# A change to a kernel

A Trainium2 kernel in raw Bass. Each change is traced through the code before it is run; then its result is given, and at the end why.

## The inputs

From the reference program:

~~~python
kernel_name = 'mk_cond_resid_d2_seqx_r2_80887e'
_drawn_inputs = setup_inputs
def setup_inputs(seed: int=0):
    np.random.seed(seed)
    _w = jnp.asarray
    def _rec_inputs():
        import jax
        import jax.numpy as jnp
        _rk = jax.random.key(seed)
        x = 0.5 + 0.2887 * jax.random.normal(jax.random.fold_in(_rk, 1), (2, 2048, 512), jnp.float32)
        _lenS = 2048 - jax.random.randint(jax.random.fold_in(_rk, 7), (2,), 0, max(1, 2048 // 4) + 1, jnp.int32)
        _lenS2 = 2048 - jax.random.randint(jax.random.fold_in(_rk, 8), (2,), 0, max(1, 2048 // 4) + 1, jnp.int32)
        condB_zX = jax.random.uniform(jax.random.fold_in(_rk, 11), (2,), jnp.float32, 0.0, 0.983423)
        condB_zY = jax.random.uniform(jax.random.fold_in(_rk, 12), (2,), jnp.float32, 0.0, 0.979075)
        condB_zR = jax.random.uniform(jax.random.fold_in(_rk, 13), (2,), jnp.float32, 0.0, 0.9968)
        itok_B_0_2 = jax.random.randint(jax.random.fold_in(_rk, 14), (2,), 0, 3, jnp.int32)
        return (x, condB_zX, condB_zY, condB_zR, itok_B_0_2)
    x, condB_zX, condB_zY, condB_zR, itok_B_0_2 = _rec_inputs()
    def _L0_cond_setup():
        import jax, jax.numpy as jnp
        import numpy as np
        key = jax.random.key(seed)
        k1, k2, k3, k4 = jax.random.split(key, 4)
        B, H, W = (64, 512, 512)
        return {'y': jax.random.uniform(k1, (B, H, W), dtype=jnp.float32), 'zX': jax.random.uniform(k2, (B, 1), dtype=jnp.float32), 'zY': jax.random.uniform(k3, (B, 1), dtype=jnp.float32), 'zR': jax.random.uniform(k4, (B, 1), dtype=jnp.float32), 'dx': 1, 'dy': 1}
    _L0_cond_all = _L0_cond_setup()
    _L0_cond_in = {k: v for k, v in _L0_cond_all.items() if k in ()}
    del _L0_cond_all
    def _L1_cond_setup():
        import jax, jax.numpy as jnp
        import numpy as np
        NEG_INF = -1e+30
        key = jax.random.key(seed)
        k1, k2, k3, k4, k5 = jax.random.split(key, 5)
        B, S, D, A = (16, 512, 512, 128)
        hidden = jax.random.normal(k1, (B, S, D), dtype=jnp.float32)
        W1 = jax.random.normal(k2, (D, A), dtype=jnp.float32) / np.sqrt(D)
        b1 = jax.random.normal(k3, (A,), dtype=jnp.float32) * 0.01
        v = jax.random.normal(k4, (A,), dtype=jnp.float32) / np.sqrt(A)
        prompt_type_ids = jax.random.randint(k5, (B,), 0, 3, dtype=jnp.int32)
        return {'hidden': hidden, 'W1': W1, 'b1': b1, 'v': v, 'prompt_type_ids': prompt_type_ids}
    _L1_cond_all = _L1_cond_setup()
    _L1_cond_in = {k: v for k, v in _L1_cond_all.items() if k in ('W1', 'b1', 'v')}
    del _L1_cond_all
    return {'x': x, 'condB_zX': condB_zX, 'condB_zY': condB_zY, 'condB_zR': condB_zR, 'itok_B_0_2': itok_B_0_2, 'L1_cond_W1': _L1_cond_in['W1'], 'L1_cond_b1': _L1_cond_in['b1'], 'L1_cond_v': _L1_cond_in['v']}
def setup_inputs(seed=0):
    import zlib
    import numpy as np
    out = dict(_drawn_inputs(seed))
    spreads = {}
    factors = {}
    for name, (base, spread) in spreads.items():
        noise = np.random.default_rng([zlib.crc32(name.encode()), seed]).standard_normal(out[name].shape)
        drawn = base * np.exp(spread * noise) if base else spread * noise
        out[name] = jnp.asarray(drawn.astype(out[name].dtype))
    for name, factor in factors.items():
        out[name] = (out[name] * factor).astype(out[name].dtype)
    return out
~~~

## The kernel

This version passes the check below. Parts that the changes do not touch are left out, as marked.

~~~python
from contextlib import ExitStack
import concourse.bass as bass
from concourse import mybir
NB = 2
S = 2048
D = 512
A = 128
P = 128
DC = D // P
R = P - 2
KG = 8
GB = 4
FULL = 2 * KG
REST = S - FULL * R
HALF = P // 2
PAIRS = NB * KG + 1
LAST = NB * FULL
TILES = LAST + 1
# ... lines 19 to 21 left out
XS = 4
OS = 6
SINGLE = 28
WHOLE = 5
# ... lines 26 to 28 left out
FIRST = 1
ASIDE = (3,) + tuple(range(5, 17))
def build(nc, x, zX, zY, zR, itok, W1, b1, v, out):
# ... lines 32 to 34 left out
    with ctx:
        def sb(name, shape, dt=f32):
            return ctx.enter_context(nc.sbuf_tensor(name, shape, dt))
        def pb(name, shape):
            return ctx.enter_context(nc.psum_tensor(name, shape, f32))
        def sem(name):
            return ctx.enter_context(nc.semaphore(name))
        X1 = sb("X1", [P, TILES, D])
        xin3 = sb("xin3", [P, XS * 2 * 3 * D])
        x3 = xin3[:, :].rearrange("p (s h q d) -> p s h q d", s=XS, h=2, q=3)
        xin = x3[:, :, :, 1, :]
# ... lines 46 to 52 left out
        M4 = sb("M4", [P, 2, GB, P])
        Mz = sb("Mz", [P, P])
        ident = sb("ident", [P, P])
        offd = sb("offd", [P, P])
        tri = sb("tri", [P, 3, P])
        maskT = sb("maskT", [P, 2, P])
        triC = sb("triC", [P, 2, P])
        onesC = sb("onesC", [P, 3, P])
        scl = sb("scl", [P, 2])
        nscl = sb("nscl", [P, 2])
        bia = sb("bia", [P, 2])
        W1s = sb("W1s", [P, DC, A])
        vb = sb("vb", [A, 2])
        zrow = sb("zrow", [1, 3, NB])
# ... lines 67 to 72 stand in the diff
        cnti = sb("cnti", [P, FULL + 2], i32)
        cnt = sb("cnt", [P, FULL + 2])
        e = sb("e", [P, TILES])
        sc = sb("sc", [P, LAST])
        cs = sb("cs", [P, NB, FULL + 1])
# ... lines 78 to 101 left out
        xps = pb("xps", [P, 2, D])
        tps = pb("tps", [P, 2, D])
        U = pb("U", [P, 2, D])
        hps = pb("hps", [P, D])
        sps = pb("sps", [P, D])
# ... lines 107 to 122 stand in the diff
        s_tok = sem("s_tok")
        s_set = sem("s_set")
        s_z = sem("s_z")
        s_zlast = sem("s_zlast")
        s_cz2 = sem("s_cz2")
        s_one = sem("s_one")
        s_con = sem("s_con")
# ... lines 130 to 132 left out
        s_msk = sem("s_msk")
        s_pool = sem("s_pool")
        s_tri = sem("s_tri")
        s_vabs = sem("s_vabs")
        s_v1 = sem("s_v1")
        s_ty = sem("s_ty")
        s_bia = sem("s_bia")
        s_fast = sem("s_fast")
# ... lines 141 to 154 left out
        s_ev = sem("s_ev")
        s_T = sem("s_T")
# ... lines 157 to 169 left out
        s_f = sem("s_f")
        s_c = sem("s_c")
# ... lines 172 to 188 left out
        def turned_as(i):
            return (i + FIRST) % 2 if i < 2 else i
# ... lines 191 to 194 left out
        def place(i):
            k, b = divmod(i, GB)
            return b // 2, R * (2 * k + b % 2)
# ... lines 198 to 201 left out
        def carried(j):
            i = in_order(j)
            n, r = place(i)
            if r == R * (FULL - 1):
                return HALF * n, LAST
            return 0, i + 1 if i % 2 == 0 else i + GB - 1
        def aside(p):
            return sum(q <= p for q in ASIDE)
# ... lines 210 to 224 stand in the diff
            return 16 * sum(1 for j in range(TILES) if j // 2 % 3 == q and (j >= SINGLE or j % 2 == 0)) + (16 if LAST // 2 % 3 == q else 0)
        @block.sync
        def _(sp):
            def load(p):
                to, done = xin[:, p % XS, :, :], s_x[p % XS]
                if p >= XS:
                    q = p - XS
                    sp.wait_ge(s_lr, q + 1)
                    if q in ASIDE:
                        sp.wait_ge(s_ux, aside(q))
                        sp.wait_ge(s_ud, aside(q))
                    else:
                        sp.wait_ge(s_sq, inside(q))
                        sp.wait_ge(s_A, inside(q))
                if p == PAIRS - 1:
                    load_last()
                    return
                if p >= WHOLE:
                    n, r = place(2 * p)
# ... lines 244 to 257 stand in the diff
                for n in range(NB):
                    at = HALF * n
                    for q in range(3):
                        up = REST + 1 if q < 2 else REST
                        sp.dma_start(to[at:at + up, q, :], x[n, S - REST - 2 + q:S - REST - 2 + q + up, :]).then_inc(done, 16)
                    sp.dma_start(to[at + REST:at + REST + 1, 2, :], x[n, S - 2:S - 1, :]).then_inc(done, 16)
            def load_near():
                p = 3
                n, r = place(2 * p)
                for q in (0, 2):
                    rows_of_two = bass.AP(tensor=x.tensor, offset=(n * S + r - 2 + q) * D, ap=[[D, P], [R * D, 2], [1, D]])
                    sp.dma_start(x3[:, p, :, q, :], rows_of_two).then_inc(s_near, 16)
# ... lines 270 to 274 left out
            def store_single(j):
                src, done = outs[:, j % OS, :], s_store[j // 2 % 3]
# ... lines 277 to 292 left out
            for k in range(KG):
                j = GB * (k - 1)
                for h in range(2):
                    p = 2 * k + 2 * XS - 1 + h
                    if p < PAIRS:
                        load(p)
                    if k >= 1:
                        store(j + 2 * h)
            for j in range(SINGLE, TILES):
                store_single(j)
# ... lines 303 to 312 stand in the diff
            act.wait_ge(s_one, 1)
            nc.scalar.activation(spare[:, :], one[:, :], ACT.Exp)
# ... lines 315 to 320 stand in the diff
                for h in range(w):
                    x_there(act, p, h)
                if p >= 3:
                    act.wait_ge(s_ev, p - 2)
                nc.scalar.activation(sq[:, p % 3, 0:w, :], xin[:, p % XS, 0:w, :], ACT.Square).then_inc(s_sq, 1)
            def factor_of_x(p):
# ... lines 327 to 329 left out
                act.wait_ge(s_ev, gone(p))
# ... lines 331 to 334 left out
                nc.scalar.activation(home(p)[:, 0:w, :], xin[:, p % XS, 0:w, :], ACT.Identity,
                                     bias=cdia[:, n:n + 1], scale=nzR[:, n:n + 1]).then_inc(s_u, 1)
            def keep_x1T(i):
                k = i // GB
                b = i - GB * k
                act.wait_ge(s_T, turned_as(i) + 1)
                if k >= 2:
                    act.wait_ge(s_h, k)
                nc.scalar.activation(x1T[:, k % 2, :, b * P:(b + 1) * P],
                                     tps[:, i % 2, :].rearrange("p (c t) -> p c t", c=DC), ACT.Copy).then_inc(s_xT, 1)
            def tanh(k):
                act.wait_ge(s_h, k + 2)
                if k >= 1:
                    act.wait_ge(s_s, k)
                if k == 0:
                    act.wait_ge(s_vb, 1)
                nc.scalar.activation(hT[:, :], hps[:, :], ACT.Tanh, bias=vb[:, 1:2]).then_inc(s_hT, 1)
            def tanh_last():
                act.wait_ge(s_hz, 1)
                nc.scalar.activation(hTz[:, :], xps[:, 0, 0:P], ACT.Tanh, bias=vb[:, 1:2]).then_inc(s_hzT, 1)
            def exp(k):
                i = GB * k
                act.wait_ge(s_s, k + 1)
                if k == 0:
                    act.wait_ge(s_bia, 2)
                nc.scalar.activation(e[:, i:i + GB], hps[:, 0:GB], ACT.Exp,
                                     bias=bia[:, 0:1], scale=scl[:, 0:1]).then_inc(s_e, 1)
            def keep_scores(k):
                i = GB * k
                act.wait_ge(s_s, k + 1)
                nc.scalar.activation(sc[:, i:i + GB], hps[:, 0:GB], ACT.Copy).then_inc(s_sc, 1)
            def exp_last():
                act.wait_ge(s_s, KG + 1)
                nc.scalar.activation(e[:, LAST:TILES], sps[:, LAST:TILES], ACT.Exp,
                                     bias=bia[:, 1:2], scale=scl[:, 1:2]).then_inc(s_e, 1)
            def weights(k, which=range(GB)):
                act.wait_ge(s_e, k + 1)
                if k >= 2:
                    act.wait_ge(s_U, GB * (k - 1))
                if k == 0:
                    act.wait_ge(s_msk, 2)
                for m in which:
                    i = in_order(GB * k + m)
                    nc.scalar.activation(M4[:, k % 2, i - GB * k, :], maskT[:, 0, :], ACT.Copy, scale=e[:, i:i + 1]).then_inc(s_M, 1)
            def weights_last():
                act.wait_ge(s_e, KG + 1)
# ... lines 381 to 388 stand in the diff
                                         scale=cnt[:, 2 * k + h:2 * k + h + 1]).then_inc(s_lc, 1)
            def carry(j):
                at, to = carried(j)
                act.wait_ge(s_U, j + 1)
                act.wait_ge(s_T, to + 1)
                nc.scalar.activation(X1[at:at + 1, to, :], bank(j)[0:1, :], ACT.Copy).then_inc(s_cz, 1)
            def carry_last():
                at, to = carried(LAST - 1)
                act.wait_ge(s_U, LAST)
                act.wait_ge(s_T, to + 1)
                for cols in HALVES:
                    nc.scalar.activation(X1[at:at + 1, to, cols], bank(LAST - 1)[0:1, cols], ACT.Copy).then_inc(s_cy, 1)
            def columns():
                act.wait_ge(s_col, 1)
                nc.scalar.activation(vb[:, :], col, ACT.Copy).then_inc(s_vb, 1)
# ... lines 404 to 409 stand in the diff
                for n in range(NB):
                    half = slice(HALF * n, HALF * (n + 1))
                    nc.scalar.activation(z[half, :, 2:3], each[half, :, n:n + 1], ACT.Copy).then_inc(s_zlast, 1)
            def halves_taken():
                act.wait_ge(s_zlast, 2)
                to = cdia[:, 2:3]
                nc.scalar.activation(nzR[:, 2:3], z[:, 2, 2:3], ACT.Copy, scale=-1.0).then_inc(s_cz2, 1)
                nc.scalar.activation(to, z[:, 0, 2:3], ACT.Identity, bias=one[:, 0:1], scale=-2.0).then_inc(s_cz2, 1)
                act.wait_ge(s_cz2, 2)
                nc.scalar.activation(spare[:, :], z[:, 1, 2:3], ACT.Identity, bias=to, scale=-2.0).then_inc(s_cz2, 1)
                act.wait_ge(s_cz2, 3)
                nc.scalar.activation(to, z[:, 2, 2:3], ACT.Identity, bias=spare[:, 0:1], scale=1.0).then_inc(s_cz2, 1)
            def biases():
                act.wait_ge(s_v1, 1)
                act.wait_ge(s_nscl, 1)
                for q in range(2):
# ... lines 426 to 445 stand in the diff
                    for i in group(k + 1)[0:2]:
# ... lines 447 to 482 stand in the diff
                    carry(j + 3)
                    weights(k, (3,))
            weights_last()
            keep_scores(KG - 1)
            for j in range(GB * (KG - 1), LAST - 1):
# ... lines 488 to 490 left out
            act.dma_start(out[1, S - REST:S, :], outs[HALF + 1:HALF + REST + 1, LAST % OS, :]).then_inc(s_store[LAST // 2 % 3], 16)
            act.wait_ge(s_fast, 1)
            short = act.value_load(fasti[0:1, 0:1])
            with act.If(short == 0):
                for n in range(NB):
# ... lines 496 to 502 left out
                    for c in range(DC):
# ... lines 504 to 508 left out
                        at = HALF * n + 1
# ... lines 510 to 514 left out
        def _(pool):
            seq = [0]
            def link(ins):
                seq[0] += 1
                ins.then_inc(s_pool, 1)
                pool.wait_ge(s_pool, seq[0])
# ... lines 521 to 526 left out
            def left_right(p):
                w = len(tiles_of(p))
                src, to = xin[:, p % XS, 0:w, :], lr[:, p % 3, 0:w, :]
                for h in range(w):
                    x_there(pool, p, h)
                if p >= 3:
                    pool.wait_ge(s_ev, p - 2)
                pool.tensor_tensor(to[:, :, 0:D:D - 1], src[:, :, 1:D - 1:D - 3], src[:, :, 1:D - 1:D - 3], ALU.add)
                pool.tensor_tensor(to[:, :, 1:D - 1], src[:, :, 0:D - 2], src[:, :, 2:D], ALU.add).then_inc(s_lr, 1)
            def above_below(p):
                w = len(tiles_of(p))
                if p < WHOLE:
                    pool.wait_ge(s_near, 32)
                else:
                    x_there(pool, p, 0)
                pool.wait_ge(s_ev, p - 2)
                pool.tensor_tensor(sq[:, p % 3, 0:w, :], x3[:, p % XS, 0:w, 0, :], x3[:, p % XS, 0:w, 2, :], ALU.add).then_inc(s_ud, 1)
            def local(p):
                left_right(p)
                if p in ASIDE:
# ... lines 547 to 553 stand in the diff
            link(pool.memset(scl[0:1, 0:1], 0.0))
            link(pool.iota(cnti[:, 0:FULL], pattern=[[R, FULL]], base=0, channel_multiplier=1))
            link(pool.iota(cnti[:, FULL:FULL + 2], pattern=[[-HALF, 2]], base=FULL * R, channel_multiplier=1))
            pool.nop().then_inc(s_pat, 1)
# ... lines 558 to 561 left out
            for side in (1, -1):
                link(pool.affine_select(out=offd[:, :], in_=offd[:, :], compare_op=ALU.not_equal, fill=1.0, base=side,
                                        pattern=[[-1, P]], channel_multiplier=1))
            pool.nop().then_inc(s_con, 1)
            pool.wait_ge(s_set, 3)
# ... lines 567 to 599 stand in the diff
        def _(dve):
            vec = nc.vector
            def chain(s):
                seq = [0]
                def link(ins):
                    seq[0] += 1
                    ins.then_inc(s, 1)
                    dve.wait_ge(s, seq[0])
                return link
            link = chain(s_dve)
            glink = [chain(s) for s in s_dg]
            def settings():
# ... lines 612 to 622 left out
                vec.nop().then_inc(s_scl, 1)
                for q, (a, b) in enumerate(((1, P), (1, HALF), (HALF + 1, P))):
                    link(vec.tensor_copy(onesC[:, q, a:b], scl[:, 0:1].to_broadcast([P, b - a])))
# ... lines 626 to 641 stand in the diff
                    dve.wait_ge(s_in, 1)
                    dve.wait_ge(s_two, 1)
                    vec.scalar_tensor_tensor(out=xps[:, h, :], in0=sq[:, 0, h, :], scalar=nzR[:, 0:1], in1=xps[:, h, :],
                                             op0=ALU.mult, op1=ALU.add).then_inc(s_part, 1)
                    dve.wait_ge(s_part, 1)
                    dve.wait_ge(s_sum, 1)
                    vec.scalar_tensor_tensor(out=X1[:, h, :], in0=lr[:, 0, h, :], scalar=z[:, 0, 0:1], in1=xps[:, h, :],
                                             op0=ALU.mult, op1=ALU.add).then_inc(s_done, 1)
            def evict(p):
# ... lines 651 to 672 left out
            def decision():
                dve.wait_ge(s_v1, 1)
                dve.wait_ge(s_ty, 1)
                vec.tensor_copy(tf[:, :], tall).then_inc(s_tok, 1)
                link(vec.tensor_scalar(f[:, 0:1], tall[:, 0:1], 0.0, None, ALU.is_equal))
                link(vec.tensor_scalar(f[:, 1:2], tall[:, 1:2], 0.0, f[:, 0:1], ALU.is_equal, ALU.mult))
                vec.tensor_scalar(fasti[:, :], total, V_MAX, f[:, 1:2], ALU.is_le, ALU.mult).then_inc(s_fast, 1)
            def types():
# ... lines 681 to 684 left out
                link(vec.tensor_scalar(t[:, 2, :], t[:, 2, :], -1.0, 1.0, ALU.mult, ALU.add))
                for k, flag in enumerate((1, 0, 2)):
                    link(vec.tensor_scalar(allow[:, k, :], t[:, flag, :], -1.0, 1.0, ALU.mult, ALU.add))
                link(vec.tensor_scalar(pen[:, :, :], allow[:, :, :], BIG, -BIG, ALU.mult, ALU.add))
                link(vec.tensor_tensor(cslope[:, :], t[:, 0, :], t[:, 1, :], ALU.subtract))
# ... lines 690 to 700 stand in the diff
                    dve.wait_ge(s_L, KG)
                    count = cnt[:, 2 * k:2 * k + 2].rearrange("p (o h) -> p o h", o=1).to_broadcast([P, NB, 2])
                    vec.tensor_tensor(sps[:, LN + i:LN + i + GB].rearrange("p (n h) -> p n h", n=NB),
                                      sps[:, LC + i:LC + i + GB].rearrange("p (n h) -> p n h", n=NB), count, ALU.mult).then_inc(s_lc, 2)
                dve.wait_ge(s_lc, 2 * k + 2)
                vec.reciprocal(fac[:, i:i + GB], sps[:, LN + i:LN + i + GB]).then_inc(s_f, 1)
            def factors_last():
                dve.wait_ge(s_Lz, 1)
                vec.tensor_tensor(sps[:, LN + LAST:LN + TILES], sps[:, LC + LAST:LC + TILES], cnt[:, FULL:FULL + 1], ALU.mult).then_inc(s_lc, 1)
                dve.wait_ge(s_lc, 2 * KG + 1)
                vec.reciprocal(fac[:, LAST:TILES], sps[:, LN + LAST:LN + TILES]).then_inc(s_f, 1)
            def output(j):
# ... lines 713 to 721 left out
                vec.scalar_tensor_tensor(out=outs[:, j % OS, :], in0=bank(j), scalar=fac[:, i:i + 1], in1=X1[:, i, :],
                                         op0=ALU.mult, op1=ALU.add).then_inc(s_o, 1)
            def output_last():
                to = outs[:, LAST % OS, :]
                dve.wait_ge(s_f, KG + 1)
                dve.wait_ge(s_store[LAST // 2 % 3], 16 * (LAST // OS))
                for h, cols in enumerate(HALVES):
                    dve.wait_ge(s_Uy, h + 1)
                    vec.scalar_tensor_tensor(out=to[:, cols], in0=tps[:, h, 0:D // 2], scalar=fac[:, LAST:TILES], in1=X1[:, LAST, cols],
                                             op0=ALU.mult, op1=ALU.add).then_inc(s_o, 1)
            def middle(j):
# ... lines 733 to 738 stand in the diff
                for j in range(GB * (KG - 1), LAST):
                    output(j)
# ... lines 741 to 770 stand in the diff
                def turned(to, full, rest):
                    for h in range(2):
                        lk(vec.transpose(tb[:, :, :], full(h)))
                        for q in range(4):
                            a, b = (1 if q == 0 else 0), (31 if q == 3 else 32)
                            for c in range(4):
                                at = R * h + 32 * q + a - 1
# ... lines 778 to 786 left out
                col = sc[:, :].rearrange("p (k b) -> p k b", b=GB)
# ... lines 788 to 821 left out
                unit = one[:, 0:1].to_broadcast([P, S])
# ... lines 823 to 831 left out
                for c in range(DC):
# ... lines 833 to 856 left out
                    lk(vec.transpose(tbm[:, 0:HALF], mF[:, FULL * R:FULL * R + HALF]))
                    for q in range(4):
                        for b in range(2):
                            at = HALF * n + 32 * b
                            lk(vec.tensor_copy(natm[at:at + 32, 32 * q:32 * q + 32], tbm[32 * q:32 * q + 32, 32 * b:32 * b + 32]))
# ... lines 862 to 877 stand in the diff
            def stencil_first():
                pe.wait_ge(s_tri, 1)
                for h, s_done in ((FIRST, s_A0), (1 - FIRST, s_A)):
                    x_there(pe, 0, h)
                    mm(xps[:, h, :], tri[:, 0, :], xin[:, 0, h, :], start=True, stop=True).then_inc(s_done, 1)
            def stencil(p):
                n = kind(p)
                pe.wait_ge(s_tri, max(n + 1, 2))
                if gone(p) >= 1:
                    pe.wait_ge(s_ev, gone(p))
                for h, i in enumerate(tiles_of(p)):
                    x_there(pe, p, h)
                    last = mm(home(p)[:, h, :], tri[:, n, :], xin[:, p % XS, h, :], start=True, stop=True)
                last.then_inc(s_A, 1)
            def turn(i):
                if i == FIRST:
                    pe.wait_ge(s_ev0, 1)
                else:
# ... lines 896 to 903 stand in the diff
            def w1_product(k, part=slice(0, GB * P)):
                pe.wait_ge(s_xT, GB * k + part.stop // P)
                if k >= 1:
                    pe.wait_ge(s_sc, k)
                else:
                    pe.wait_ge(s_w, 16)
                for c in range(DC):
                    last = mm(hps[:, part], W1s[:, c, :], x1T[:, k % 2, c, part], start=(c == 0), stop=(c == DC - 1))
                last.then_inc(s_h, 1)
            def w1_last():
                pe.wait_ge(s_xT, TILES)
                pe.wait_ge(s_ev, PAIRS)
                for c in range(DC):
                    last = mm(xps[:, 0, 0:P], W1s[:, c, :], x1T[:, KG % 2, c, 0:P], start=(c == 0), stop=(c == DC - 1))
                last.then_inc(s_hz, 1)
            def scores(k):
                pe.wait_ge(s_hT, k + 1)
                for b in range(GB):
                    last = mm(hps[:, b:b + 1], hT[:, b * P:(b + 1) * P], vb[:, 0:1], start=True, stop=True)
                last.then_inc(s_s, 1)
            def scores_last():
                pe.wait_ge(s_hzT, 1)
                pe.wait_ge(s_f, KG - 1)
                pe.wait_ge(s_fast, 1)
                mm(sps[:, LAST:TILES], hTz[:, :], vb[:, 0:1], start=True, stop=True).then_inc(s_s, 1)
            def lengths(k):
                i = GB * k
                to = sps[:, LC + i:LC + i + GB]
                pe.wait_ge(s_e, KG + 1 if k == KG - 1 else k + 1)
                pe.wait_ge(s_cs, 2 * k + 2)
                if k >= 1:
                    pe.wait_ge(s_f, k)
# ... lines 936 to 941 stand in the diff
                mm(to, triC[:, 0, :], e[:, i:i + GB], start=True, stop=False)
                mm(to, onesC[:, 0, :], cs[:, :, 2 * k:2 * k + 2], start=False, stop=True).then_inc(s_L, 1)
            def lengths_last():
                to = sps[:, LC + LAST:LC + TILES]
                pe.wait_ge(s_cs, 2 * KG + 1)
                pe.wait_ge(s_f, KG)
                mm(to, triC[:, 1, :], e[:, LAST:TILES], start=True, stop=False)
                mm(to, onesC[:, 1, :], cs[:, 0, FULL:FULL + 1], start=False, stop=False)
                mm(to, onesC[:, 2, :], cs[:, 1, FULL:FULL + 1], start=False, stop=True).then_inc(s_Lz, 1)
            def pooled(j):
                i, k = in_order(j), j // GB
                pe.wait_ge(s_M, j + 1)
                if j >= 2:
# ... lines 955 to 960 stand in the diff
            def pooled_last():
                pe.wait_ge(s_M, TILES)
                pe.wait_ge(s_cz, LAST - 1)
                for h, cols in enumerate(HALVES):
                    pe.wait_ge(s_cy, h + 1)
                    mm(tps[:, h, 0:D // 2], Mz[:, :], X1[:, LAST, cols], start=True, stop=True).then_inc(s_Uy, 1)
            def warm(*widths):
                for w in widths:
# ... lines 969 to 1021 stand in the diff
            pooled_last()
_INS = ["x", "condB_zX", "condB_zY", "condB_zR", "itok_B_0_2", "L1_cond_W1", "L1_cond_b1", "L1_cond_v"]
# ... lines 1024 to 1037 left out
~~~

## The check

Each version is built for the chip and then run in the instruction-level simulator with its race detector on. The run must end, and the outputs must be finite and agree with the reference within bounds. A version can fail by a data race, a semaphore race, a deadlock, NaN or inf, wrong values, a read of memory that it has not written, or a refusal by the build. The simulator fills memory that was never written with NaN and refuses most reads of bytes that still belong to an earlier tile. The race detector takes semaphore waits and drains, with what follows from them, as order. Queue order serves between TensorE's matmuls and transposes, except in the row-tile case below; on another engine it does not order a compute instruction's write after an earlier compute instruction's read, whatever the distance. It also counts as data races, when nothing orders them, two engines on one PSUM bank and 32-partition quadrant, reads included; two matmuls from different row tiles of one tiling mode into one bank and quadrant; and two Pool instructions in which different Q7 cores both read or both write the same 16 partitions, the cores being counted from each operand's start partition. A wait on an engine's compute instruction covers its earlier compute instructions. Most reads of SBUF or PSUM bytes last written under another tensor's name are refused, padding included.

## Change 1, to the kernel above

~~~diff
--- before.py
+++ after.py
@@ -67,6 +67,7 @@
         vabs = sb("vabs", [A, 1])
         z = sb("z", [P, 3, 3])
         cdia = sb("cdia", [P, 3])
+        off = sb("off", [P, 2])
         nzR = sb("nzR", [P, 3])
         one = sb("one", [P, 1])
         spare = sb("spare", [P, 1])
@@ -107,16 +108,19 @@
         LC, LN = 64, 128
         unit = hTz[0:1, :]
         rows = M4[0:1, 1, 0:2, :]
-        minus = M4[0:1, 1, 2, :]
-        zall, col = sps[:, 256:262], tps[:, 0, 0:2]
-        dia = sps[:, 268:270]
+        zall, col = sps[:, 256:262], sps[:, 268:270]
         total, tall = sps[:, 264:265], sps[:, 265:267]
         s_x = [[sem(f"s_x_slot{k}_{h}") for h in range(2)] for k in range(XS)]
         s_small = sem("s_small")
+        s_edge = sem("s_edge")
         s_ti = sem("s_ti")
         s_w = sem("s_w")
         s_rows = sem("s_rows")
         s_zall = sem("s_zall")
+        s_off = sem("s_off")
+        s_dia = sem("s_dia")
+        s_sel = sem("s_sel")
+        s_mk = sem("s_mk")
         s_col = sem("s_col")
         s_vb = sem("s_vb")
         s_tf = sem("s_tf")
@@ -210,15 +214,15 @@
         def inside(p):
             return p + 1 - aside(p)
         def home(p):
-            return U if p in (1, 3) else xps
+            return U if p in (1, 3, 5) else xps
         def gone(p):
-            return {1: 0, 2: 1, 3: 2, 4: 3}.get(p, p)
+            return {1: 0, 2: 1, 3: 2, 4: 3, 5: 4, 6: 5}.get(p, p)
         def loads_of(p, h):
             if p == PAIRS - 1:
                 return 8 if h == 0 else 0
-            if p >= WHOLE:
+            if p >= NB:
                 return 1 if h == 0 else 0
-            return 3 if p < NB and h == 0 else 1
+            return 1
         def loaded(p, h):
             return 16 * sum(loads_of(q, h) for q in range(p % XS, p + 1, XS))
         def stored(q):
@@ -244,14 +248,15 @@
                     rows_of_three = bass.AP(tensor=x.tensor, offset=(n * S + r - 2) * D, ap=[[D, P], [R * D, 2], [1, 3 * D]])
                     sp.dma_start(x3[:, p % XS, :, :, :].rearrange("p h q d -> p h (q d)"), rows_of_three).then_inc(done[0], 16)
                     return
+                if p >= NB:
+                    n, r = place(2 * p)
+                    rows_of_one = bass.AP(tensor=x.tensor, offset=(n * S + r - 1) * D, ap=[[D, P], [R * D, 2], [1, D]])
+                    sp.dma_start(to, rows_of_one).then_inc(done[0], 16)
+                    return
                 for h in (FIRST, 1 - FIRST):
                     n, r = place(2 * p + h)
-                    if r == 0:
-                        sp.dma_start(to[2:P, h, :], x[n, 1:P - 1, :]).then_inc(done[h], 16)
-                        sp.dma_start(to[0:1, h, :], x[n, 1:2, :]).then_inc(done[h], 16)
-                        sp.dma_start(to[1:2, h, :], x[n, 0:1, :]).then_inc(done[h], 16)
-                    else:
-                        sp.dma_start(to[:, h, :], x[n, r - 1:r - 1 + P, :]).then_inc(done[h], 16)
+                    up = 2 if r == 0 else 0
+                    sp.dma_start(to[up:P, h, :], x[n, r - 1 + up:r - 1 + P, :]).then_inc(done[h], 16)
             def load_last():
                 done = s_x[(PAIRS - 1) % XS][0]
                 to = x3[:, (PAIRS - 1) % XS, 0, :, :]
@@ -303,10 +308,15 @@
             for q in range(OS // 2):
                 sp.wait_ge(s_store[q], stored(q))
         def x_there(eng, p, h):
-            eng.wait_ge(s_x[p % XS][h], loaded(p, h))
+            if loads_of(p, h) > 0:
+                eng.wait_ge(s_x[p % XS][h], loaded(p, h))
+            if p < NB and h == 0:
+                eng.wait_ge(s_edge, 32)
         @block.scalar
         def _(act):
             act.dma_start(zrow[:, 0, :], zX.rearrange("(o n) -> o n", o=1)).then_inc(s_small, 16)
+            for at, row in ((0, 1), (1, 0)):
+                act.dma_start(xin[at:at + 1, 0:NB, 0, :], x[:, row:row + 1, :].rearrange("n o d -> o n d")).then_inc(s_edge, 16)
             act.dma_start(rows[:, 0, :], v.rearrange("(o a) -> o a", o=1)).then_inc(s_rows, 16)
             act.dma_start(rows[:, 1, :], b1.rearrange("(o a) -> o a", o=1)).then_inc(s_rows, 16)
             act.dma_start(ti[:, :], itok.rearrange("(o n) -> o n", o=1)).then_inc(s_ti, 16)
@@ -315,6 +325,9 @@
             def squared_first():
                 for h, s_done in ((FIRST, s_sq0), (1 - FIRST, s_sq)):
                     x_there(act, 0, h)
+                    if h != FIRST:
+                        act.wait_ge(s_off, 1)
+                        nc.scalar.activation(cdia[:, 0:2], off[:, :], ACT.Identity, bias=one[:, 0:1]).then_inc(s_dia, 1)
                     nc.scalar.activation(sq[:, 0, h, :], xin[:, 0, h, :], ACT.Square).then_inc(s_done, 1)
             def squared(p):
                 w = len(tiles_of(p))
@@ -381,8 +394,6 @@
                 nc.scalar.activation(Mz[:, :], maskT[:, 1, :], ACT.Copy, scale=e[:, LAST:TILES]).then_inc(s_M, 1)
             def counted(k):
                 act.wait_ge(s_L, k + 1)
-                if k == 0:
-                    act.wait_ge(s_msk, 2)
                 for h in range(2):
                     i = GB * k + h
                     nc.scalar.activation(sps[:, LN + i:LN + i + 3:2], sps[:, LC + i:LC + i + 3:2], ACT.Copy,
@@ -404,6 +415,23 @@
                 nc.scalar.activation(vabs[:, :], col[:, 0:1], ACT.Abs).then_inc(s_vabs, 1)
                 act.wait_ge(s_ti, 16)
                 nc.scalar.activation(tfrow[:, :], ti[:, :], ACT.Copy).then_inc(s_tf, 1)
+            def masks():
+                act.wait_ge(s_sel, 1)
+                other = maskT[0:HALF, 1, HALF:P]
+                nc.scalar.activation(other, other, ACT.Copy, scale=0.0).then_inc(s_mk, 1)
+                act.wait_ge(s_mk, 1)
+                nc.scalar.activation(triC[:, :, :], maskT[:, :, :], ACT.Copy).then_inc(s_mk, 1)
+                act.wait_ge(s_mk, 2)
+                for to in (triC[0:1, :, 1:P], triC[HALF:HALF + 1, 1, HALF + 1:P]):
+                    nc.scalar.activation(to, to, ACT.Copy, scale=0.0).then_inc(s_mk, 1)
+                nc.scalar.activation(maskT[:, 0, 0:1], scl[:, 0:1], ACT.Copy).then_inc(s_mk, 1)
+                act.wait_ge(s_mk, 5)
+                nc.scalar.activation(maskT[0:1, 0, 0:1], one[0:1, 0:1], ACT.Copy).then_inc(s_msk, 1)
+            def first_carries():
+                for n in range(NB):
+                    i = 2 * n
+                    act.wait_ge(s_T, turned_as(i) + 1)
+                    nc.scalar.activation(X1[0:1, i, :], one[0:1, 0:1].to_broadcast([1, D]), ACT.Copy, scale=0.0).then_inc(s_c, 1)
             def halves():
                 act.wait_ge(s_tri, 2)
                 each = zall.rearrange("p (q n) -> p q n", n=NB)
@@ -426,20 +454,30 @@
                     nc.scalar.activation(bia[:, q:q + 1], total, ACT.Copy, scale=nscl[:, q:q + 1]).then_inc(s_bia, 1)
             squared_first()
             squared(1)
-            columns()
             halves()
             squared(2)
+            masks()
             for i in (FIRST, 1 - FIRST):
                 keep_x1T(i)
             factor_of_x(3)
             for i in (2, 3):
                 keep_x1T(i)
+            columns()
+            squared(4)
             act.wait_ge(s_scl, 1)
             nc.scalar.activation(nscl[:, :], scl[:, :], ACT.Copy, scale=-1.0).then_inc(s_nscl, 1)
+            for i in (4, 5):
+                keep_x1T(i)
             biases()
-            halves_taken()
-            squared(4)
-            for k in range(KG):
+            factor_of_x(5)
+            tanh(0)
+            for i in (6, 7):
+                keep_x1T(i)
+            exp(0)
+            keep_scores(0)
+            weights(0)
+            first_carries()
+            for k in range(1, KG):
                 j = GB * (k - 1)
                 tanh(k)
                 if k + 1 < KG:
@@ -447,36 +485,29 @@
                         keep_x1T(i)
                 else:
                     keep_x1T(LAST)
-                if k >= 1:
-                    carry(j)
-                    if k == KG - 1:
-                        tanh_last()
-                    carry(j + 1)
-                if 2 * k + 4 in ASIDE and 2 * k + 4 < PAIRS - 1:
+                counted(k - 1)
+                carry(j)
+                if k == KG - 1:
+                    tanh_last()
+                carry(j + 1)
+                if 2 * k + 4 < PAIRS - 1:
                     factor_of_x(2 * k + 4)
-                if 2 * k + 6 < PAIRS and 2 * k + 6 not in ASIDE:
-                    squared(2 * k + 6)
                 exp(k)
                 if k + 1 < KG:
                     keep_scores(k)
+                    if 2 * k + 4 == PAIRS - 1:
+                        factor_of_x(PAIRS - 1)
                     for i in group(k + 1)[2:4]:
                         keep_x1T(i)
-                else:
-                    exp_last()
-                if k == 0:
-                    factor_of_x(2 * k + 5)
-                    counted(k)
-                    weights(k)
-                elif k + 1 < KG:
-                    if 2 * k + 4 == PAIRS - 1:
-                        factor_of_x(PAIRS - 1)
                     carry(j + 2)
                     carry(j + 3)
-                    counted(k)
                     if 2 * k + 5 < PAIRS:
                         factor_of_x(2 * k + 5)
                     weights(k)
-                else:
+                    if k == 1:
+                        halves_taken()
+                else:
+                    exp_last()
                     weights(k, (0, 1))
                     carry(j + 2)
                     weights(k, (2,))
@@ -547,7 +578,6 @@
                     above_below(p)
             pool.memset(one[:, :], 1.0).then_inc(s_one, 1)
             pool.memset(unit, 1.0).then_inc(s_one, 1)
-            pool.memset(minus, -2.0).then_inc(s_one, 1)
             link(pool.memset(scl[:, 0:1], 1.0))
             link(pool.affine_select(out=scl[:, 0:1], in_=scl[:, 0:1], compare_op=ALU.is_ge, fill=0.0, base=R,
                                     pattern=[[0, 1]], channel_multiplier=-1))
@@ -567,33 +597,20 @@
             for q in range(2):
                 link(pool.affine_select(out=maskT[:, q, :], in_=maskT[:, q, :], compare_op=ALU.is_ge, fill=0.0, base=0,
                                         pattern=[[1, P]], channel_multiplier=-1))
-            def masks():
-                link(pool.memset(maskT[0:HALF, 1, HALF:P], 0.0))
-                link(pool.tensor_copy(triC[:, :, :], maskT[:, :, :]))
-                link(pool.memset(triC[0:1, :, 1:P], 0.0))
-                link(pool.memset(triC[HALF:HALF + 1, 1, HALF + 1:P], 0.0))
-                link(pool.tensor_copy(maskT[:, 0, 0:1], scl[:, 0:1]))
-                link(pool.memset(maskT[0:1, 0, 0:1], 1.0))
-                pool.nop().then_inc(s_msk, 1)
+            pool.nop().then_inc(s_sel, 1)
             def sums(k):
                 for h in range(2):
                     pool.wait_ge(s_e, k + 1)
                     pool.wait_ge(s_cs, 2 * k + h + 1)
                     q = 2 * k + h
                     pool.tensor_tensor(cs[:, :, q + 1], cs[:, :, q], e[:, GB * k + h:GB * k + h + 3:2], ALU.add).then_inc(s_cs, 1)
-            masks()
             left_right_first()
             for p in range(1, 5):
                 local(p)
             for k in range(KG):
-                if k == 0:
-                    left_right(5)
-                    sums(0)
-                    above_below(5)
-                else:
-                    if 2 * k + 5 < PAIRS:
-                        local(2 * k + 5)
-                    sums(k)
+                if 2 * k + 5 < PAIRS:
+                    local(2 * k + 5)
+                sums(k)
                 if 2 * k + 6 < PAIRS:
                     local(2 * k + 6)
         @block.vector
@@ -626,16 +643,25 @@
                 link(vec.tensor_copy(cnt[:, :], cnti[:, :]))
                 link(vec.tensor_copy(cnt[HALF:P, FULL:FULL + 1], cnt[HALF:P, FULL + 1:FULL + 2]))
                 vec.memset(cnt[0:1, :], 1.0).then_inc(s_msk, 1)
+            def constants():
+                dve.wait_ge(s_zall, 1)
+                vec.tensor_copy(z[:, :, 0:2], zall.rearrange("p (q n) -> p q n", n=NB)).then_inc(s_z, 1)
+                dve.wait_ge(s_z, 1)
+                link(vec.scalar_tensor_tensor(out=off[:, :], in0=zall[:, 0:2], scalar=-2.0, in1=z[:, 2, 0:2], op0=ALU.mult, op1=ALU.add))
+                vec.scalar_tensor_tensor(out=off[:, :], in0=zall[:, 2:4], scalar=-2.0, in1=off[:, :],
+                                         op0=ALU.mult, op1=ALU.add).then_inc(s_off, 1)
+                dve.wait_ge(s_off, 1)
+                dve.wait_ge(s_con, 1)
             def tridiagonal(n):
                 by = U[:, 0, n * P:(n + 1) * P]
-                link(vec.scalar_tensor_tensor(out=by, in0=ident[:, :], scalar=dia[:, n:n + 1], in1=ident[:, :],
-                                              op0=ALU.mult, op1=ALU.add))
-                vec.scalar_tensor_tensor(out=tri[:, n, :], in0=offd[:, :], scalar=zall[:, NB + n:NB + n + 1], in1=by,
+                if n == 0:
+                    link(vec.scalar_tensor_tensor(out=by, in0=ident[:, :], scalar=off[:, n:n + 1], in1=ident[:, :],
+                                                  op0=ALU.mult, op1=ALU.add))
+                else:
+                    dve.wait_ge(s_dia, 1)
+                    link(vec.tensor_scalar(by, ident[:, :], cdia[:, n:n + 1], None, ALU.mult))
+                vec.scalar_tensor_tensor(out=tri[:, n, :], in0=offd[:, :], scalar=z[:, 1, n:n + 1], in1=by,
                                          op0=ALU.mult, op1=ALU.add).then_inc(s_tri, 1)
-            def constants():
-                link(vec.tensor_scalar(nzR[:, 0:2], zall[:, 4:6], -1.0, None, ALU.mult))
-                link(vec.tensor_scalar(cdia[:, 0:2], dia, 1.0, None, ALU.add))
-                vec.tensor_copy(z[:, :, 0:2], zall.rearrange("p (q n) -> p q n", n=NB)).then_inc(s_z, 1)
             def evict_first():
                 for h, s_in, s_two, s_sum, s_part, s_done in ((FIRST, s_A0, s_sq0, s_lr0, s_sqd0, s_ev0),
                                                               (1 - FIRST, s_A, s_sq, s_lr, s_sqd, s_ev)):
@@ -690,11 +716,6 @@
                 link(vec.tensor_scalar(cbase[:, :], t[:, 1, :], float(S + 1), None, ALU.mult))
                 link(vec.scalar_tensor_tensor(out=cbase[:, :], in0=t[:, 2, :], scalar=float(S - 1), in1=cbase[:, :],
                                               op0=ALU.mult, op1=ALU.add))
-            def first_carries():
-                for n in range(NB):
-                    i = 2 * n
-                    dve.wait_ge(s_T, turned_as(i) + 1)
-                    vec.memset(X1[0:1, i, :], 0.0).then_inc(s_c, 1)
             def factors(k):
                 i = GB * k
                 if k == KG - 1:
@@ -733,6 +754,7 @@
                 output(j)
                 output(j + 1)
             def ending():
+                factors(KG - 2)
                 middle(GB * (KG - 2))
                 middle(GB * (KG - 2) + 2)
                 factors(KG - 1)
@@ -741,30 +763,25 @@
                 factors_last()
                 output_last()
             settings()
-            dve.wait_ge(s_con, 1)
-            dve.wait_ge(s_zall, 1)
+            constants()
             tridiagonal(0)
-            constants()
+            link(vec.tensor_scalar(nzR[:, 0:2], zall[:, 4:6], -1.0, None, ALU.mult))
             tridiagonal(1)
-            dve.wait_ge(s_z, 1)
             evict_first()
             for p in range(1, 4):
                 evict(p)
-            for k in range(KG - 1):
+            evict(4)
+            evict(5)
+            for k in range(1, KG - 1):
                 j = GB * (k - 1)
-                if k >= 1:
-                    middle(j)
-                if 2 * k + 4 < PAIRS - 1:
-                    evict(2 * k + 4)
-                if k >= 1:
-                    middle(j + 2)
-                else:
-                    first_carries()
-                if 2 * k + 5 < PAIRS - 1:
+                factors(k - 1)
+                middle(j)
+                evict(2 * k + 4)
+                if k == KG - 2:
+                    decision()
+                middle(j + 2)
+                if 2 * k + 5 < PAIRS:
                     evict(2 * k + 5)
-                else:
-                    evict(PAIRS - 1)
-                factors(k)
             def general(n):
                 lk = glink[n]
                 a_f, b_f, a_b, b_b = (ab[:, q, :] for q in range(4))
@@ -862,16 +879,15 @@
                     half = slice(HALF * n, HALF * (n + 1))
                     lk(vec.tensor_tensor(natm[half, :], natm[half, :], X1[half, LAST, cols], ALU.add))
                     vec.nop().then_inc(s_nat[n], 1)
-            decision()
-            ending()
             dve.wait_ge(s_fast, 1)
             short = dve.value_load(fasti[0:1, 0:1])
             with dve.If(short == 0):
+                ending()
                 types()
                 for n in range(NB):
                     general(n)
             with dve.Else():
-                dve.nop()
+                ending()
         @block.tensor
         def _(pe):
             mm = nc.tensor.matmul
@@ -896,8 +912,6 @@
                     pe.wait_ge(s_ev, i // 2 + 1)
                 if i >= 2:
                     pe.wait_ge(s_xT, turned_as(i - 2) + 1)
-                else:
-                    pe.wait_ge(s_vabs, 1)
                 for c in range(DC):
                     last = nc.tensor.transpose(tps[:, i % 2, c * P:(c + 1) * P], X1[:, i, c * P:(c + 1) * P], ident[:, :])
                 last.then_inc(s_T, 1)
@@ -936,6 +950,8 @@
                 else:
                     pe.wait_ge(s_msk, 2)
                     pe.wait_ge(s_bia, 2)
+                if k == KG - 2:
+                    pe.wait_ge(s_fast, 1)
                 if k == TYPES:
                     pe.wait_ge(s_tf, 1)
                     mm(tall, unit, tfrow[:, :], start=True, stop=True).then_inc(s_ty, 1)
@@ -955,6 +971,7 @@
                     pe.wait_ge(s_cz, j - 1)
                 else:
                     pe.wait_ge(s_c, j + 1)
+                    pe.wait_ge(s_ev, 6)
                 if 2 <= j < LAST - 2:
                     pe.wait_ge(s_o, j - 1)
                 mm(bank(j), M4[:, k % 2, i - GB * k, :], X1[:, i, :], start=True, stop=True).then_inc(s_U, 1)
@@ -969,53 +986,53 @@
                     mm(hps[:, 0:w], one[:, 0:1].to_broadcast([P, P]), one[:, 0:1].to_broadcast([P, w]), start=True, stop=True)
             pe.wait_ge(s_one, 1)
             warm(512, 320)
-            pe.wait_ge(s_one, 3)
+            pe.wait_ge(s_one, 2)
             pe.wait_ge(s_small, 48)
-            mm(dia, unit, zrow[:, 2, :], start=True, stop=False)
-            mm(dia, minus, zrow[:, 0, :], start=False, stop=False)
-            mm(dia, minus, zrow[:, 1, :], start=False, stop=True)
             mm(zall, unit, zrow[:, :, :], start=True, stop=True).then_inc(s_zall, 1)
-            warm(384)
+            warm(512)
             stencil_first()
-            pe.wait_ge(s_rows, 32)
-            mm(col[:, 0:1], rows[:, 0, :], one[0:1, 0:1], start=True, stop=True)
-            mm(col[:, 1:2], rows[:, 1, :], one[0:1, 0:1], start=True, stop=True).then_inc(s_col, 1)
             stencil(1)
             for i in (FIRST, 1 - FIRST):
                 turn(i)
             stencil(2)
             for i in (2, 3):
                 turn(i)
+            pe.wait_ge(s_rows, 32)
+            pe.wait_ge(s_zlast, 2)
+            mm(col[:, 0:1], rows[:, 0, :], one[0:1, 0:1], start=True, stop=True)
+            mm(col[:, 1:2], rows[:, 1, :], one[0:1, 0:1], start=True, stop=True).then_inc(s_col, 1)
             w1_product(0, slice(0, 2 * P))
-            pe.wait_ge(s_zlast, 2)
+            stencil(4)
+            for i in (4, 5):
+                turn(i)
+            pe.wait_ge(s_vabs, 1)
             mm(total, one[:, 0:1].to_broadcast([A, P]), vabs[:, :], start=True, stop=True).then_inc(s_v1, 1)
             w1_product(0, slice(2 * P, GB * P))
-            for k in range(KG):
+            for i in (6, 7):
+                turn(i)
+            scores(0)
+            for k in range(1, KG):
                 j = GB * (k - 1)
-                if k >= 1:
-                    w1_product(k)
+                w1_product(k)
                 if k + 1 < KG:
                     for i in group(k + 1)[0:2]:
                         turn(i)
                 else:
                     turn(LAST)
-                if k >= 1:
-                    pooled(j)
-                    if k == KG - 1:
-                        w1_last()
-                    pooled(j + 1)
-                if 2 * k + 4 < PAIRS - 1 and 2 * k + 4 not in ASIDE:
-                    stencil(2 * k + 4)
+                lengths(k - 1)
+                pooled(j)
+                if k == KG - 1:
+                    w1_last()
+                pooled(j + 1)
                 scores(k)
                 if k == KG - 1:
                     scores_last()
-                if k + 1 < KG:
+                else:
                     for i in group(k + 1)[2:4]:
                         turn(i)
-                if k >= 1:
-                    pooled(j + 2)
-                    pooled(j + 3)
-                lengths(k)
+                pooled(j + 2)
+                pooled(j + 3)
+            lengths(KG - 1)
             for j in range(GB * (KG - 1), LAST):
                 pooled(j)
             lengths_last()
~~~

### Trace

1. Hunks in order.
 - New tensor `off`; `minus` and `dia` go; `col` moves from the `tps` bank to `sps[:, 268:270]`; semaphores `s_edge, s_off, s_dia, s_sel, s_mk`.
 - `home` and `gone`: pair 5 goes to `U`; gone(5)=4, gone(6)=5.
 - Loads: pairs 2 to 4 become one DMA each; rows 0 and 1 of tiles 0 and 2 come by two ACT DMAs on `s_edge`.
 - ACT: computes `cdia`, takes `masks` and `first_carries`; its prologue and loop are reordered, with `counted(k-1)` one trip later.
 - Pool: `masks` removed, `s_sel` added.
 - DVE: `constants` makes `off`; loop starts at 1; `factors` one trip later; `decision` at k=6; `ending` inside the branch.
 - PE: `lengths(k-1)`, an `s_fast` wait at lengths(6), pooled waits `s_ev` 6, loop starts at 1, `s_vabs` wait leaves `turn`.

2. Loads. Pair 0 holds tiles 0 and 1, with place(0)=(0,0); pair 1 has place(2)=(1,0). `xin[at:at + 1, 0:NB, 0, :]` is slots 0 and 1, h=0, shape [1,2,512], and `x[:, row:row + 1, :]` turned is [1,2,512]. Row 1 lands at partition 0 and row 0 at partition 1, as the removed lines had it. The main DMA fills partitions 2 to 127 from x[n,1:127]: disjoint from the edges. For p=2, r=252, so `rows_of_one` starts at row 251 for h=0 and 377 for h=1, as before.

3. Do the counts agree? Slot 0: pair 0 gives 16 on each h, pair 4 gives 16 on h=0; `loaded(4,0)`=32, and h=1 is skipped because `loads_of(4, 1)` is 0, while h=0 was waited first by the same consumer. `s_edge` ends at 32, so the wait needs both DMAs in full; the Trainium skill's DMA page warns that only the full count means landed, which this is. Pair 4 overwrites slot 0 only after `s_lr`, `s_sq`, `s_A` ≥ 1, all from h=0 consumers past `s_edge`.

4. Constants. off = -2zX + zR, then -2zY added, each VectorE step taking one PSUM input. The first step is linked, the second raises `s_off` to 1. ACT makes cdia = off + 1. tridiagonal(0) uses ident*off + ident; tridiagonal(1) waits `s_dia` and uses ident*cdia: both equal the old diagonal. `z[:, 1, n]` is zY, waited by `s_z`.
 Can ACT read its own `cdia` in factor_of_x(3) too early? `halves` waits `s_tri` 2, and that follows the DVE wait on `s_dia` 1, so the write is complete. `nzR` is linked before tridiagonal(1), hence also under `s_tri` 2, and evict_first follows the link.

5. The `sps` bank, where `col` now lives. Accesses in order: zall matmul; DVE reads under `s_zall`, all over before `s_tri` 2; ACT reads in `halves`, ending with `s_zlast` 2; col matmuls wait `s_zlast` 2; ACT reads col under `s_col`, ending with `s_vabs`; the total matmul waits `s_vabs`; ACT reads total under `s_v1`, ending `s_bia` 2; lengths(0) waits `s_bia` 2. No two engines overlap in the bank. With `col` out of `tps`, the removed `s_vabs` wait in `turn` protected nothing that remains.

6. Masks on ACT. `maskT` is finished by Pool links before the `s_sel` nop. The zeroed corner raises `s_mk` 1, the triC copy 2, two triC rows 3 and 4, the scl column 5; waits at 1, 2 and 5 stand between dependent steps. The last copy raises `s_msk`, DVE's `cnt` memset the other, so 2 means both. Start partitions are 0 and 64. `scl` column 0 is written by Pool before `s_sel`. `counted(0)` loses its `s_msk` wait, but lengths(0) waits `s_msk` 2 before `s_L`; that covers `cnt`.
 The `minus` memset raised `s_one` to 3; PE now asks 2, matching `one` and `unit`.

7. PSUM for x. factor_of_x(5) writes U after `s_ev` ≥ 4, so evict(3) has read U. `s_ev` is p+1 after pair p. Pair 6 writes xps after 5, so evict(4) is past. pooled(0) and pooled(1) write U after `s_ev` 6, that is evict(5). tridiagonal scratch in U ends before stencil(1), which waits `s_tri` 2.

8. Is there a cycle in the prologue? PE: turn 1,0, stencil(2), turn 2,3, col, half w1, stencil(4), turn 4,5, total, other half, turn 6,7, scores(0). ACT: masks, keep 1,0, factor 3, keep 2,3, columns, squared(4), keep 4,5, biases, factor 5, tanh(0), keep 6,7, exp(0). turn(4) needs `s_xT` 3 and `s_ev` 3; biases needs `s_v1`, issued after turn 5, whose keep is earlier on ACT; tanh(0) needs `s_h` 2. DVE runs evict 1 to 5 with no need of tanh. Load(5) needs q=1 counts of 2. Pool reaches local(5) before sums(0). No cycle forms.

9. Trip k=1. PE: w1(1) wants `s_xT` 8 and `s_sc` 1, both from the prologue; turn(8) wants `s_ev` 5; lengths(0) wants `s_cs` 2; pooled(0) wants `s_c` 1 and `s_M` 1. ACT counted(0) precedes carry(0), so factors(0) gets `s_lc` 2. pooled(2) wants `s_o` 1 and `s_cz` 1, given by middle(0) and carry(0). evict(6) needs factor_of_x(6), issued after carry(1). carry(3) goes to tile 6, `s_T` 7, already turned. evict(7) follows middle(2), whose pooled(2), pooled(3) do not wait for it. `first_carries` writes row 0 of tiles 0 and 2 after their turns, and pooled waits `s_c`.

10. Middle and late trips. k=3: lengths(2) asks `s_f` 2, given by factors(1) at DVE k=2. k=6: DVE runs factors(5), middle(20), evict(16), decision. Does decision read `sps` against PE? lengths(6) waits `s_f` 6 and `s_fast` 1; counted(6) needs lengths(6). Both sides are closed. Could decision wait on lengths(6) through `s_ty`? That needs TYPES to be 6 or more; its line is left out, and nothing printed puts it there.

11. k=7. scores_last wants `s_f` 7. DVE leaves its loop after output(23), loads `fasti`, and begins factors(6) in either branch; this wants `s_lc` 14 from counted(6), which follows lengths(6). pooled(26) wants `s_o` 25, from middle(24). factors(7) waits `s_L` 8; lengths(7) waits `s_e` 9, after exp_last has read sps. Each branch holds one `ending`, so totals of `s_o` and `s_f` are unchanged.

12. halves_taken at the end of ACT k=1 precedes factor_of_x(16) at k=6, whose `s_u` increment covers it for evict(16). Aside pairs: 3 and 5 in the prologue, 6 to 15 in trips 1 to 5, 16 at k=6; each once. squared covers 0, 1, 2, 4, giving `s_sq` 4, matching inside(4). `rows` in M4 slot 1 is read before `s_col`, well before weights(1).

13. Weighing. No printed line yields a failure. The riskiest new access is `col` in the shared `sps` bank, closed by `s_zlast` 2, `s_vabs` and `s_bia`; next is decision at k=6, closed by `s_fast` in lengths(6), with the unseen TYPES as the residual risk of deadlock. The forecast is a pass.

Verdict before the run: it passes the check (chance of passing: 77 in 100).

### Result

The version passed the check. It also gave the right result on a Trainium2 chip.

## Why change 1 passed

A near version failed with a data race:

~~~text
PsumBankConflict: PSUM bank conflict (core 0): PE WRITE(sps) and the earlier DVE READ(sps) both use PSUM bank 7, partitions 0-31, and nothing orders them: the earlier instruction is DVE instruction #106 and engine PE is only synchronized with DVE instructions through #103.
Prior Instruction I-1174 : DVE TensorCopy wait:S[s_ty]>=1 out=[dt.float32@tf_set:[[2, 128], [1, 2]]] in=[dt.float32@sps_set+265:[[512, 128], [1, 2]]]  update:S[s_tok]++1
[cut]
~~~

From that version to this one:

~~~diff
--- before.py
+++ after.py
@@ -778,4 +778,6 @@
                 middle(j)
                 evict(2 * k + 4)
+                if k == KG - 2:
+                    decision()
                 middle(j + 2)
                 if 2 * k + 5 < PAIRS:
@@ -878,5 +880,4 @@
                     lk(vec.tensor_tensor(natm[half, :], natm[half, :], X1[half, LAST, cols], ALU.add))
                     vec.nop().then_inc(s_nat[n], 1)
-            decision()
             dve.wait_ge(s_fast, 1)
             short = dve.value_load(fasti[0:1, 0:1])
@@ -950,4 +951,6 @@
                     pe.wait_ge(s_msk, 2)
                     pe.wait_ge(s_bia, 2)
+                if k == KG - 2:
+                    pe.wait_ge(s_fast, 1)
                 if k == TYPES:
                     pe.wait_ge(s_tf, 1)
~~~

The easiest place to break is `decision`, which reads `total` and `tall` in the `sps` bank while PE keeps writing lengths there. The change moves `factors(k - 1)` one trip later, so `factors(6)` runs only in `ending`. Before the change the loop itself ran `factors(6)`, which needs lengths(6), so a later `decision()` came after that write; lengths(7) followed the `s_fast` wait in `scores_last`.

In the near version `decision()` followed the loop, and of DVE's semaphores lengths(6) on PE itself waited only for `s_f` 6, given by `factors(5)`. Its matmuls could run beside the copy of `tall`. The message names that copy, `sps_set+265`, PSUM bank 7 and an unordered PE write; it does not name the matmul, which is likely the first one of lengths(6).

Here `if k == KG - 2: pe.wait_ge(s_fast, 1)` holds lengths(6) until the last reading instruction of `decision` has completed, and the copy's `s_tok` is earlier on the same engine. Before that, `factors(5)` needed lengths(5), so earlier PE writes are past. Placing `decision()` at k=6 lets the wait be met early. The rule is the checker's: two engines on one bank and quadrant need an order. The Trainium skill's PSUM page states the same hazard for the chip.

The trace in hindsight. Step 10 decided it: `s_fast` in lengths(6) orders PE after `decision`, and the step asked whether the two could wait on each other. Step 11 closed the other side, since `factors(6)` needs `s_lc` 14 and lengths(7) waits for `s_f` 7.

The open doubt was TYPES, whose line is left out. With 6 or 7, the `tall` matmul would stand behind the `s_fast` wait that `decision` must satisfy, a deadlock; the passing run shows TYPES is at most 5. Step 9's carry(3) to tile 6 rests on `in_order`, whose lines are left out.

To carry over. When a change delays work whose waits incidentally ordered another engine's writes to a shared PSUM bank, recheck each reader in that bank against the next write, and check that any new wait cannot block the instruction that feeds the reader.
